# A change to a kernel

A Trainium2 kernel in raw Bass. Each change is traced through the code before it is run; then its result is given, and at the end why.

## The inputs

The reference program's inputs, by name, type and shape:

~~~text
x: float32 [16, 128, 128]
ctx_1024: float32 [16, 77, 128]
L0_attn_Wq: float32 [128, 128]
L0_attn_bq: float32 [128]
L0_attn_Wk: float32 [128, 128]
L0_attn_bk: float32 [128]
L0_attn_Wv: float32 [128, 128]
L0_attn_bv: float32 [128]
L0_attn_Wo: float32 [128, 128]
L0_attn_bo: float32 [128]
L0_attn_rel_table: float32 [129, 8]
L0_xattn_Wq: float32 [128, 1024]
L0_xattn_Wk: float32 [128, 1024]
L0_xattn_Wv: float32 [128, 1024]
L0_xattn_Wo: float32 [1024, 128]
L0_ffn_router_w: float32 [8, 128]
L0_ffn_router_b: float32 [8]
L0_ffn_experts_inter: float32 [7, 128, 512]
L0_ffn_experts_out: float32 [7, 512, 128]
L1_attn_q_w: float32 [128, 128]
L1_attn_k_w: float32 [128, 128]
L1_attn_v_w: float32 [128, 128]
L1_attn_Wq: float32 [16, 16, 8]
L1_attn_Wk: float32 [16, 16, 8]
L1_attn_g_w: float32 [256, 128]
L1_attn_g_b: float32 [256]
L1_attn_base_decay_logits: float32 [16, 16]
L1_attn_out_w: float32 [128, 128]
L1_attn_out_b: float32 [128]
L1_attn_ln_g: float32 [128]
L1_attn_ln_b: float32 [128]
L1_xattn_in_proj_weight: float32 [384, 128]
L1_xattn_in_proj_bias: float32 [384]
L1_xattn_out_proj_weight: float32 [128, 128]
L1_xattn_out_proj_bias: float32 [128]
L1_ffn_w1: float32 [512, 128]
L1_ffn_conv_w: float32 [512, 1, 3]
L1_ffn_conv_b: float32 [512]
L1_ffn_w2: float32 [128, 512]
~~~

## The kernel

This version passes the check below. Parts that the changes do not touch are left out, as marked.

~~~python
from contextlib import ExitStack
import numpy as np
import concourse.bass as bass
from concourse import mybir
F32 = mybir.dt.float32
BF16 = mybir.dt.bfloat16
U32 = mybir.dt.uint32
ALU = mybir.AluOpType
ACT = mybir.ActivationFunctionType
AX = mybir.AxisListType
P = 128
B = 16
C = 77
H = 16
# ... lines 15 to 18 left out
M = 2 * P - 1
RROW = H * M
E = 7
HID = 512
HC = HID // P
CAP = B * P // (E + 1)
SLOTS = E * CAP
R = 16
# ... lines 27 to 32 stand in the diff
PART_A = {"a0_wq": P, "a0_wk": P, "a0_wv": P, "a0_rel": 4 * P, "a0_rel_last": H,
          "a0_bv": P, "a0_bq": 1, "a0_bk": 1, "head8": 4}
PART_K = {"c0_wk": H * XH}
PART_B = {"c0_wv": H * XH, "a0_wo": P, "c0_wq": H * XH, "c0_wo": XC * P, "m_router": E + 1}
PART_L = {"a1_wqs": P, "a1_wk": P, "a1_wks": P, "a1_wv": P, "a1_wg": H * R, "a1_rq": 2 * P, "a1_rk": 2 * P,
          "a1_wo": P, "c1_wq": P, "c1_wk": P, "c1_wv": P, "c1_wo": P, "a1_wq": P}
PART_F = {"f_w1": HID, "f_w2": HC * P}
COLUMNS = {"c1_bq": 1, "c1_bk": 1, "a1_gb": 2, "a1_decay": 2}
# ... lines 41 to 59 left out
ORDER1 = {
    "pe": ("a_t2:1 a_t3:1 b_t1:-1 b_t2:-1 b_t3:-1 a_s:2 keys:2 b_q a_v:1 b_s0 b_s1 a_qkv:4 b_v0:-1 b_v1:-1 "
            "a_out:1 b_out:-1 rel_last:4 b_r:-2 v0 b_lg:-2 rel:4 b_x:1 a_t0:2 a_t1:2 r_rank:-3 b_t0").split(),
    "dve": ("a_t3 b_t1:-2 b_t3:-2 a_m0:1 b_qhi:-1 a_m1:1 b_m0:-1 b_m1:-1 b_l0:-1 b_m2:-1 b_l1:-1 b_l2:-1 a_div "
            "b_norm:-3 b_u0:-2 b_m3:-1 b_u1:-2 a_qkv:3 b_l3:-1 b_sum0:-1 a_add b_rec0:-1 a_st rel_last:3 "
            "b_add:-2 a_ag b_sum1:-1 a_ln r_p1:-4 r_n:-5 b_lg:-3 r_w:-19 r_a:-3 r_b:-4 b_st:-2 r_s:-3 r_p0:-3 "
            "b_rec1:-1 b_ag:-2 v0:-1 a_t1:1 r_rows:-4 r_c:-4").split(),
    "act": ("a_e0:4 b_qlo:2 a_e1:4 a_e2:4 a_v:3 a_qkv:6 b_e0:2 keys:4 b_e1:2 a_e3:4 b_e2:2 b_e3:2 b_r a_ln:3 "
            "v0:2 r_a rel0:6 rel1:6 b_x:3 rel2:6 rel3:6 a_t0:4 b_ln:1 b_t0:2 a_t2:4 b_t2:2").split(),
    "pool": "b_n0:1 b_n1:1 r_send:-9 rel_fill:5".split(),
    "sp": "load_rel:5 store_rel:6".split(),
}
UNTIL1 = 14
TAIL1 = {
    "pe": ("a_t0:12 a_t2:12 rel:14 b_x:13 v0:13 b_s0:12 b_t1:10 a_out:13 b_t2:9 r_rank:13 b_s1:13 r_rank:8 "
# ... lines 75 to 85 left out
            "a_v:11 a_v:12 b_x:10 a_t3:12 b_t0:12 keys:15").split(),
    "dve": ("r_rows:13 b_m3:10 r_w:9 b_t3:9 b_m2:12 b_l2:10 b_m0:12 a_st:11 b_add:11 b_u1:10 b_t3:10 b_u0:9 "
# ... lines 88 to 109 left out
            "a_t1:12 b_u0:11 r_rows:8 b_u1:11 b_ag:10 a_t3:12 r_w:6 b_norm:8").split(),
    "act": ("b_e0:12 b_t2:9 b_t2:10 b_e3:14 b_e3:10 b_t0:14 a_e3:12 b_qlo:10 a_t2:15 a_e0:12 a_qkv:15 a_t2:12 "
# ... lines 112 to 116 left out
            "b_x:15 a_ln:12 b_x:12 b_qlo:13 b_e1:13 a_ln:14 a_v:11 a_e3:13 b_e2:14 b_ln:14 a_e0:15 b_e3:12 "
            "v0:10 v0:15 b_qlo:12 r_a:15 b_ln:8 b_e1:12 b_t2:15 b_x:14 a_v:15 a_e2:15 keys:14 b_t2:13 b_e2:12 "
            "keys:15 a_e1:14 r_a:11 r_a:9 b_e1:10 a_e1:12 b_t2:12 b_ln:12 b_r:9 b_e0:14 a_ln:15 keys:12 a_v:12 "
            "b_t2:11 b_t0:12 b_t0:13 a_e2:12 b_t0:11 a_e2:13 b_e0:11 rel2:15 b_e0:13 b_t0:10 b_e2:11 a_ln:11 "
            "b_r:8").split(),
    "pool": ("rel_fill:14 r_send:5 b_n1:11 r_send:6 r_send:3 b_n0:15 b_n0:13 b_n1:15 r_send:7 r_send:4 r_send:8 "
            "rel_fill:15 b_n0:12 r_send:9 r_send:1 r_send:10 r_send:11 b_n1:13 r_send:12 b_n1:14 r_send:13 "
            "b_n0:14 b_n1:12 r_send:14 b_n0:11 r_send:15 r_send:0 r_send:2").split(),
# ... lines 125 to 132 stand in the diff
            "d_gate:2 d_q:2 e_m0:1 e_m1:1 e_m2:1 e_m3:1 d_k:2 d_m0:2 d_m1:2").split(),
    "act": ("e_e2 d_v:1 e_e3 c_ln:2 d_ln:1 e_v d_x:2 d_ln2:1 f_turn:-1 e_ln e_x:1 d_gates:2 e_q:1 f_ln:-1 f_x "
            "d_sig:2 e_nm:1 f_exp f_sig e_e0:1 e_e1:1").split(),
    "pool": "gather:2 e_res d_res:2 d_fade:2".split(),
    "sp": "f_store:2".split(),
}
BEGUN1 = dict.fromkeys(("a_qkv", "rel", "rel0", "rel1", "rel2", "rel3", "rel_last", "rel_fill"), 2)
BEGUN2 = {**dict.fromkeys(("c_s0", "c_s1", "c_st", "c_ag", "c_ln", "c_norm", "d_x", "d_qk", "d_gv", "d_gates", "d_gate",
                           "d_sig", "d_fade", "d_r0", "d_r1", "d_rope", "d_rank"), 1), "gather": 2}
def rounds(order, until=B + 24, tail=()):
    left = {}
    for i in range(-8, until):
        for entry in order:
# ... lines 146 to 154 left out
def decoder(nc, x_in, xT_in, cT_in, w_a, w_k, w_b, w_l, w_f, w_up, w_down, columns, rows, conv, consts, out,
            rel_dram, xg_dram, yg_dram):
    with ExitStack() as ctx:
        def sb(name, shape, dt=F32):
            return ctx.enter_context(nc.sbuf_tensor(name, shape, dt))
        def sem(name):
            return ctx.enter_context(nc.semaphore(name))
        bank = [ctx.enter_context(nc.psum_tensor(f"bank{i}", [P, 512], F32)) for i in range(8)]
# ... lines 163 to 246 left out
        w1e = rext[:, :, :].rearrange("p h m -> p (h m)")[:, 0:E * HID]
# ... lines 248 to 255 left out
        wconv = flat0[:, at:at + 3 * HID].rearrange("p (i n) -> p i n", i=3)
        at += 3 * HID
        scd = flat0[:, at:at + H * P].rearrange("p (h i) -> p h i", h=H)
# ... lines 259 to 263 left out
        qd = kbd[0][:, :, :].rearrange("p (c a) t -> p c a t", c=2)
        kd = kbd[1][:, 0:2, :]
# ... lines 266 to 269 left out
        hqT = oTb[:, 0:2, :].rearrange("p h i -> p (h i)").bitcast(BF16)
        xd = oTb[:, 2, :]
        y2, xb, xb2, xe = (oTb[:, i, :] for i in (3, 4, 5, 6))
        xTd, xTe, oTd, rbe, oTe, qe = oTa[:], xTb[:], xTr[:], rba[:], q[0][:], q[1][:]
        g = [[pTa[:, 3 * k + i, :] for i in range(3)] for k in range(2)]
        pTe = pTb
        dqm = rb[:, 0:4, :].rearrange("p (c a) t -> p c a t", c=2)
        dk, dq = rb[:, 4:6, :], rb[:, 6:8, :]
# ... lines 278 to 285 stand in the diff
        def strip(i):
            return slice(32 * i, 32 * i + 32)
        def half(i):
            return slice(64 * i, 64 * i + 64)
        def heads(v):
            return v.rearrange("p q (a c) -> p q a c", c=40)[:, :, :, 0:DH]
        def by_head(ap):
            return ap.rearrange("p (q a d) -> p q a d", q=4, a=4)
# ... lines 294 to 300 left out
        pre_pool, pre_act, pre_ones = sem("pre_pool"), sem("pre_act"), sem("pre_ones")
# ... lines 302 to 313 left out
        var, inv = ({k: sem(f"{k}_{n}") for k in "abcdDef"} for n in ("var", "inv"))
# ... lines 315 to 324 left out
        w_sum, w_mean, w_ready = (sem(n) for n in ("w_sum", "w_mean", "w_ready"))
        xb_ready = {k: sem(f"xb_{k}") for k in "de"}
        d_qk, d_gv, d_gate0, d_gate1, d_gate, d_faded, d_v, d_rope, d_rank, d_qkd, d_att, d_masked = (sem(n) for n in (
            "d_qk", "d_gv", "d_gate0", "d_gate1", "d_gate", "d_faded", "d_v", "d_rope", "d_rank", "d_qkd", "d_att",
            "d_masked"))
        f_xd, f_xT_ps, f_xT, f_h, f_e, f_e1, f_sig, f_hq, f_hT, f_hT_sb = (sem(n) for n in (
            "f_xd", "f_xT_ps", "f_xT", "f_h", "f_e", "f_e1", "f_sig", "f_hq", "f_hT", "f_hT_sb"))
        def need(eng, s, value):
            if value > 0:
                eng.wait_ge(s, value)
# ... lines 335 to 341 left out
        def _(sp):
# ... lines 343 to 374 left out
            sp.dma_start(cbias, conv[3:4].partition_broadcast(32)).then_inc(ld_conv, 16)
# ... lines 376 to 391 left out
        @block.gpsimd
        def _(pool):
            G = nc.gpsimd
            G.memset(ones[:], 1.0).then_inc(pre_ones, 1)
            G.memset(eps[:], EPS).then_inc(pre_ones, 1)
            for t in va:
                G.memset(t[:], 0.0).then_inc(pre_pool, 1)
            G.memset(nmb[:], 0.0).then_inc(pre_pool, 1)
# ... lines 400 to 407 stand in the diff
                pool.wait_ge(r_mid, 4 * t + 4)
                shape = [P, H, MAX_REL - 1]
                G.tensor_tensor(rext[:, :, 0:MAX_REL - 1], rext[:, :, MAX_REL - 1:MAX_REL].broadcast_to(shape),
                                ones[:, 0:1].unsqueeze(2).broadcast_to(shape), ALU.mult).then_inc(r_left, 1)
                pool.wait_ge(r_lastc, t + 1)
                if t == 0:
                    return
                shape = [P, H, MAX_REL]
                G.tensor_tensor(rext[:, :, MAX_REL - 1 + P:M], rl[:].unsqueeze(2).broadcast_to(shape),
# ... lines 417 to 420 left out
            for t in range(0, B, 4):
                G.tensor_tensor(x_all[:, t:t + 4, :], x_all[:, t:t + 4, :],
                                row("a0_bo").unsqueeze(1).broadcast_to([P, 4, P]), ALU.add).then_inc(xb_ready["d"], 1)
            rel_fill(1)
            def b_even_(j):
                def f(t):
                    pool.wait_ge(recips["b"], 2 * t + 1 + j)
                    part = slice(8 * j, 8 * j + 8)
                    G.tensor_tensor(pB[:, part, :], pB[:, part, :], recb[:, part].unsqueeze(2).broadcast_to([P, 8, C]),
                                    ALU.mult).then_inc(b_even, 1)
                return f
            def send(t):
# ... lines 433 to 435 left out
                for k in range(2):
                    G.indirect_dma_start(
# ... lines 438 to 441 left out
            def gather(t):
# ... lines 443 to 448 left out
                need(pool, var["c"], t - 2)
                for k in range(2):
                    G.indirect_dma_start(
                        out=g[k][t % 3], out_offset=None, in_=yg_dram if t else yg_dram[0:(E + 1) * P], in_offset=bass.IndirectOffsetOnAxis(
                            ap=of_slot[:, 2 * t + k:2 * t + k + 1], axis=0)).then_inc(ld_g[t % 3], 16)
            def d_res(t):
# ... lines 455 to 459 left out
                G.tensor_tensor(xb, x_all[:, t, :], row("a1_bo"), ALU.add).then_inc(xb_ready["d"], 1)
                G.tensor_tensor(xb2, x_all[:, t, :], row("a1_lnb"), ALU.add).then_inc(xb_ready["d"], 1)
            def e_res(t):
                pool.wait_ge(normed["D"], t + 1)
                need(pool, var["e"], t)
                G.tensor_tensor(xe, xD[t % 2], row("c1_bo"), ALU.add).then_inc(xb_ready["e"], 1)
            def d_fade(t):
                pool.wait_ge(d_gate, t + 1)
                G.tensor_tensor(eg, eg, dk, ALU.mult).then_inc(d_faded, 1)
            pool.wait_ge(ld_conv, 32)
            pool.wait_ge(w_ready, 2)
            G.tensor_tensor(wconv, wconv, fw[:, 0:HID].unsqueeze(1).broadcast_to([P, 3, HID]), ALU.mult
                            ).then_inc(w_ready, 1)
# ... lines 473 to 478 left out
        def _(pe):
            def mm(out_, lhsT, rhs, start=True, stop=True):
                return pe.matmul(out_, lhsT, rhs, start=start, stop=stop)
            def idle(b, n):
                for _ in range(n):
                    mm(bank[b][:, 0:2 * P], ones[:], k_sb[:, 0:2 * P])
# ... lines 485 to 495 left out
            def rel_scores(t):
# ... lines 497 to 500 left out
                need(pe, var["a"], t - 2)
                for i in range(4):
                    mm(bank[i][:], q[t % 3][strip(i), :], w("a0_rel")[strip(i), :]).then_inc(r_s, 1)
# ... lines 504 to 514 left out
            def a_scores(t):
# ... lines 516 to 519 left out
                for i in range(4):
                    mm(bank[i][:], q[t % 3][strip(i), :], kbd[t % 3][strip(i), :, :]).then_inc(scores["a"], 1)
            def a_turn(i):
                def f(t):
                    pe.wait_ge(exped["a"], 4 * t + i + 1)
                    if t + 2 < B:
                        pe.wait_ge(r_mid, 4 * (t + 2) + i + 1)
                    need(pe, oT_ready["a"], t)
                    need(pe, var["a"], t)
                    for a in range(4):
                        last = pe.transpose(bank[i][:, a * P:(a + 1) * P], sc[:, 4 * i + a, :], ident)
                    last.then_inc(a_turned, 1)
                return f
            def head_products(ps, v, pT, nk):
                for a in range(4):
                    for s in range(4):
                        mm(ps[strip(s), 0:P], v[0:nk, s, 32 * a:32 * a + 32], pT[0:nk, 4 * s + a, :],
                           start=(a == 0), stop=(a == 3))
            def head_sums(ps, pT, nk):
                for a in range(4):
                    for s in range(4):
                        last = mm(ps[strip(s), P:2 * P], const("onesband", 32 * a, 32 * a + 32)[0:nk, :],
# ... lines 542 to 574 left out
                def f(t):
                    pe.wait_ge(b_qhi if j else b_qlo, t + 1)
                    if j == 0:
                        need(pe, b_pT_act, 2 * t - 1)
                        need(pe, b_pT_dve, 2 * t - 1)
                    for c in range(4 * j, 4 * j + 4):
                        for i in range(2):
                            last = mm(bank[(4 if j else 6) + i][:, (c % 4) * C:(c % 4 + 1) * C], q0[half(i), c, :],
                                      k0[half(i), t, c, :])
                            if c % 4 == 3:
                                last.then_inc(scores["b"], 1)
                return f
            def b_turn(i):
                def f(t):
                    pe.wait_ge(b_even, 2 * t + 1 + i // 2)
                    if i == 0:
                        pe.wait_ge(v_lo, t + 1)
                        if t + 1 < B:
                            pe.wait_ge(xT_ready["a"], t + 2)
                    if i == 1:
                        need(pe, var["b"], t)
                    if i == 2:
                        pe.wait_ge(v_hi, t + 1)
                    if i == 3:
                        need(pe, lg_sb, t - 1)
                        if t - 3 in BATCH_AT and t + 1 < B:
                            pe.wait_ge(r_slots, 2 * sum(1 for b in BATCHES if b[1] <= t - 2) - 1)
                    for a in range(4):
                        last = pe.transpose(bank[(6, 7, 4, 5)[i]][0:C, a * P:(a + 1) * P], pB[:, 4 * i + a, :], ident)
                    last.then_inc(turned, 1)
                return f
            def less_max(ps, ready):
                for a in range(4):
                    for i in range(4):
                        last = mm(ps[i][0:C, a * P:(a + 1) * P], picksel[strip(i), a, :], nmT[strip(i), :],
# ... lines 610 to 614 left out
            def b_values(j):
                def f(t):
                    if t == B - 2 and j == 0:
                        idle(3, 6)
                    pe.wait_ge(b_pT_act, 2 * t + 1 + j)
                    pe.wait_ge(b_pT_dve, 2 * t + 1 + j)
                    if t + 1 < B:
                        pe.wait_ge(maxed["b"], 4 * (t + 1) + 1 + 2 * j)
                    for u in range(2):
                        for v in range(2):
                            for s in range(4):
                                h = 4 * (2 * j + u) + s
                                last = mm(bank[4 if j else 6][strip(s), (2 * u + v) * P:(2 * u + v + 1) * P],
                                          v0[0:C, h, 32 * v:32 * v + 32], pTb[0:C, at_key(h), :])
                    last.then_inc(values["b"], 1)
# ... lines 630 to 645 left out
            def b_r(t):
                if t == B - 1:
                    idle(3, 5)
# ... lines 649 to 656 left out
            def b_lg(t):
                if t == B - 2:
                    idle(3, 3)
                pe.wait_ge(xT_ready["b"], t + 1)
                mm(bank[5][:, P:P + E + 1], xTr[:], w("m_router")).then_inc(logits, 1)
            def rank(t):
# ... lines 663 to 666 left out
                if t >= B - 2:
                    idle(3, 5)
# ... lines 669 to 685 left out
            rel_last(0)
            rel_scores(0)
            keys(0, 12)
            a_qkv_(1)
            keys(12, 14)
            rel_last(1)
            rel_scores(1)
# ... lines 693 to 699 stand in the diff
                "b_x": b_x, "b_q": b_q_, "b_s0": b_scores(0), "b_s1": b_scores(1), **{f"b_t{i}": b_turn(i) for i in range(4)},
                "b_v0": b_values(0), "b_v1": b_values(1), "b_out": b_out,
                "v0": v0_, "b_r": b_r, "b_lg": b_lg, "r_rank": rank}, BEGUN1, UNTIL1, TAIL1["pe"])
            pe.wait_ge(ld_wl, 16)
            flat = cT[:, :, :].rearrange("p b j -> p (b j)")
            for i, (lo, hi) in enumerate(((0, 6), (6, 11), (11, 16))):
                mm(bank[i][:, 0:(hi - lo) * C], w("c1_wk"), flat[:, lo * C:hi * C]).then_inc(k0_ps, 1)
            idle(3, 15)
# ... lines 708 to 716 left out
            def m_up_(n):
# ... lines 718 to 721 left out
                for c in range(HC):
                    last = mm(bank[4 + n % 3][:, c * P:(c + 1) * P],
                              w1e[:, n % E * HID + c * P:n % E * HID + (c + 1) * P], xgT[:, n, :])
                last.then_inc(m_up, 1)
            def m_down_(n):
# ... lines 727 to 729 left out
                if n == 1:
                    pe.wait_ge(w_ready, 1)
                need(pe, m_y_dve if n % 2 else m_y_act, n // 2)
                for c in range(HC):
                    last = mm(bank[7 if n % 2 else 3][:, 0:P], hid[n % 4][:, c, :],
                              w2e[:, (n % E * HC + c) * P:(n % E * HC + c + 1) * P], start=(c == 0), stop=(c == HC - 1))
                last.then_inc(m_down, 1)
            def d_x(t):
                pe.wait_ge(normed["c"], t + 1)
                need(pe, var["d"], t)
# ... lines 740 to 746 stand in the diff
            def d_gv_(t):
                pe.wait_ge(xT_ready["c"], t + 1)
                need(pe, oT_ready["d"], t)
                mm(bank[2][:, 0:P], w("a1_wg", 0, P), xTd)
                mm(bank[2][:, P:2 * P], w("a1_wg", P, 2 * P), xTd)
                mm(bank[2][:, 2 * P:3 * P], xTd, w("a1_wv")).then_inc(d_gv, 1)
            def d_rank_(t):
                pe.wait_ge(d_rope, t + 1)
                for i, name in enumerate(("a1_rq", "a1_rk")):
                    for c in range(2):
# ... lines 757 to 779 stand in the diff
                pe.wait_ge(d_masked, 4 * t + 4)
                for a in range(4):
                    for s in range(4):
                        h = 4 * s + a
                        c, i, u = h // 8, h % 8 // 2, h % 2
                        last = mm(bank[2][strip(s), 0:P], vd[:, s, 32 * a:32 * a + 32], scd[:, 4 * i + 2 * c + u, :],
                                  start=(a == 0), stop=(a == 3))
                last.then_inc(values["d"], 1)
            def d_out(t):
                pe.wait_ge(oT_ready["d"], t + 1)
                mm(bank[0][:, 0:P], oTd, w("a1_wo")).then_inc(proj["d"], 1)
            def e_x(t):
# ... lines 792 to 794 left out
            def e_q_(t):
                if t == B - 1:
                    idle(1, 2)
                pe.wait_ge(xT_ready["D"], t + 1)
                mm(bank[3][:, P:2 * P], w("c1_wq"), xTe).then_inc(b_q, 1)
            def e_scores(t):
                pe.wait_ge(b_qlo, B + t + 1)
                need(pe, var["e"], t)
                pe.wait_ge(v_hi, B + t + 1)
                for i in range(4):
                    mm(bank[3 + i][:, 0:4 * C], qe[strip(i), :], k1bd[strip(i), :, t * C:(t + 1) * C]
                       ).then_inc(scores["b"], 1)
            def e_nm(t):
                pe.wait_ge(maxed["b"], 4 * (B + t) + 4)
                pe.transpose(bank[6][:, 3 * P:4 * P], nme[:], ident).then_inc(nm_ps, 1)
            def e_turn(t):
                pe.wait_ge(nm_sb, t + 1)
                for a in range(4):
                    for i in range(4):
                        mm(bank[3 + i][0:C, a * P:(a + 1) * P], k1bd[strip(i), a, t * C:(t + 1) * C], qe[strip(i), :],
                           start=(a == 0), stop=False)
            def e_inj(t):
                less_max(bank[3:7], turned)
            def e_values(t):
                if t == B - 1:
                    idle(1, 4)
# ... lines 821 to 823 left out
            def e_out(t):
                pe.wait_ge(oT_ready["e"], t + 1)
                mm(bank[4][:, 0:P], oTe, w("c1_wo")).then_inc(proj["e"], 1)
            def v1(t):
                pe.wait_ge(exped["b"], 4 * (B + t))
                mm(bank[5][0:C, 0:P], cT[:, t, :], w("c1_wv")).then_inc(v_ps, 1)
            def f_x(t):
                if t >= B - 2:
# ... lines 832 to 837 stand in the diff
                mm(bank[7][:], onesrow[:], cbrow[:], stop=False)
                for i in range(3):
                    last = mm(bank[7][:], xdT[:, i:i + P], wconv[:, i, :], start=False, stop=(i == 2))
                last.then_inc(f_h, 1)
            def f_turn(t):
                if t == B - 1:
                    idle(1, 9)
                pe.wait_ge(f_hq, t + 1)
# ... lines 846 to 848 left out
            def f_down(t):
# ... lines 850 to 856 left out
            for n in range(2 * E):
                if n + 2 < 2 * E:
                    m_up_(n + 2)
                m_down_(n)
                if n == 11:
                    d_x(0)
                if n == 12:
                    d_qk_(0)
                    d_gv_(0)
            d_rank_(0)
            pe.wait_ge(m_y_act, 7)
# ... lines 868 to 874 stand in the diff
        @block.scalar
        def _(act):
            A = nc.scalar
            A.dma_start(wk, w_k).then_inc(ld_keys, 16)
            A.dma_start(k_sb[:], consts).then_inc(ld_c, 16)
            A.dma_start(col_sb[:], columns).then_inc(ld_c, 16)
            A.dma_start(x_all[:], x_in).then_inc(ld_x, 16)
            A.dma_start(wb[:], w_b).then_inc(ld_wb, 16)
# ... lines 883 to 893 left out
                def f(t):
                    if i == 0:
                        need(act, st_rel, 16 * t)
                    act.wait_ge(r_s, 4 * t + i + 1)
                    A.activation(rext[:, 4 * i:4 * i + 4, MAX_REL - 1:MAX_REL - 1 + P],
                                 bank[i][:].rearrange("p (a r) -> p a r", a=4), ACT.Copy).then_inc(r_mid, 1)
# ... lines 900 to 911 left out
                def f(t):
                    act.wait_ge(maxed["a"], 4 * t + i + 1)
                    for h in range(4 * i, 4 * i + 4):
                        last = A.activation(sc[:, h, :], sc[:, h, :], ACT.Exp, bias=nmxa[:, h:h + 1], scale=-1.0)
                    last.then_inc(exped["a"], 1)
                return f
            def a_turn(i):
                def f(t):
                    act.wait_ge(a_turned, 4 * t + i + 1)
                    need(act, values["a"], t)
                    A.activation(pTa[:, 4 * i:4 * i + 4, :], bank[i][:].rearrange("p (a i) -> p a i", a=4), ACT.Copy
                                 ).then_inc(a_pT_act, 1)
                return f
            def head_recips(k, b, dst):
                def f(t):
                    act.wait_ge(values[k], t + 1)
                    step(A.activation(dst, bank[b][:, P:2 * P], ACT.Ln))
                    A.activation(dst, dst, ACT.Exp, scale=-1.0).then_inc(recips[k], 1)
                return f
            def deviation(k):
                def f(t):
                    act.wait_ge(var[k], t + 1)
                    step(A.activation(lnv[k][:], mv[k][:, 1:2], ACT.Ln, bias=eps[:]))
                    A.activation(rstd[k][:], lnv[k][:], ACT.Exp, scale=-0.5).then_inc(inv[k], 1)
                return f
            def copy_T(came, b, dst, ready, lo=0, base=0):
                def f(t):
                    act.wait_ge(came, base + t + 1)
                    A.activation(dst, bank[b][:, lo:lo + P], ACT.Copy).then_inc(ready, 1)
# ... lines 941 to 945 left out
                def f(t):
                    act.wait_ge(turned, 4 * (base + t) + i + 1)
                    A.activation(dst[0:C, 4 * i:4 * i + 4, :], bank[b][0:C, :].rearrange("p (a i) -> p a i", a=4),
                                 ACT.Exp).then_inc(exped["b"], 1)
                return f
            def b_exp(i):
                def f(t):
                    act.wait_ge(maxed["b"], 4 * t + i + 1)
                    part = pB[:, 4 * i:4 * i + 4, :]
                    A.activation(part, part, ACT.Exp).then_inc(exped["b"], 1)
                return f
            def b_turn(i):
                def f(t):
                    act.wait_ge(turned, 4 * t + i + 1)
                    need(act, values["b"], 2 * (t - 1) + 1 + i // 2)
                    A.activation(pTb[0:C, 4 * i:4 * i + 4, :], bank[(6, 7, 4, 5)[i]][0:C, :].rearrange(
                        "p (a i) -> p a i", a=4), ACT.Copy).then_inc(b_pT_act, 1)
# ... lines 963 to 977 left out
                key_chunk(n)
            a_q_(1)
            for n in range(12, 14):
                key_chunk(n)
            for i in range(4):
                rel_mid(i)(1)
            for n in range(14, 18):
# ... lines 985 to 991 stand in the diff
                "a_t0": a_turn(0), "a_t2": a_turn(2), "a_v": head_recips("a", 0, rba[:]), "a_ln": deviation("a"),
                "b_x": copy_T(xT_ps["a"], 6, xTb[:], xT_ready["a"]), "b_qlo": b_qlo_,
                **{f"b_e{i}": b_exp(i) for i in range(4)},
                "b_t0": b_turn(0), "b_t2": b_turn(2), "b_ln": deviation("b"), "v0": v0_,
                "b_r": copy_T(xT_ps["b"], 5, xTr[:], xT_ready["b"]), "r_a": route}, BEGUN1, UNTIL1, TAIL1["act"])
            dlo = C_AT["a1_decay"][0]
            step(A.activation(loglam[:], col_sb[:, dlo:dlo + 2], ACT.Exp, scale=-1.0))
# ... lines 999 to 1017 left out
            def d_gates(t):
                act.wait_ge(d_gv, t + 1)
# ... lines 1020 to 1024 left out
                A.activation(heads(vd), by_head(bank[2][:, 2 * P:3 * P]), ACT.Copy).then_inc(d_v, 1)
            def d_sig(t):
                act.wait_ge(d_gate1, t + 1)
                step(A.activation(eg, eg, ACT.Ln, bias=1.0))
                A.activation(eg, eg, ACT.Exp, scale=-1.0).then_inc(d_gate, 1)
# ... lines 1030 to 1032 left out
            def f_exp(t):
                act.wait_ge(f_h, t + 1)
                A.activation(he, bank[7][:], ACT.Exp, scale=-1.0).then_inc(f_e, 1)
            def f_sig_(t):
                act.wait_ge(f_e1, t + 1)
                step(A.activation(he, he, ACT.Ln, bias=1.0))
                A.activation(he, he, ACT.Exp, scale=-1.0).then_inc(f_sig, 1)
            def f_turn(t):
                act.wait_ge(f_hT, t + 1)
                A.activation(hqT, bank[7][:], ACT.Copy, bias=-ROUND).then_inc(f_hT_sb, 1)
            c_ln, d_x = deviation("c"), copy_T(xT_ps["c"], 0, xTd, xT_ready["c"])
# ... lines 1044 to 1046 left out
            for n in range(0, 2 * E, 2):
                if n + 2 < 2 * E:
                    m_hid(n + 2)
                if n == 12:
                    c_ln(0)
                    d_x(0)
                m_y(n)
            d_gates(0)
            d_sig(0)
            run(ORDER2["act"], {
                "c_ln": c_ln, "d_x": d_x, "d_gates": d_gates,
                "d_sig": d_sig, "d_v": copy_T(values["d"], 2, oTd, oT_ready["d"]), "d_ln": deviation("d"),
                "d_ln2": deviation("D"), "e_x": copy_T(xT_ps["D"], 3, xTe, xT_ready["D"]), "e_q": e_q_,
                "e_nm": copy_T(nm_ps, 6, nmTe[:], nm_sb, 3 * P),
                **{f"e_e{i}": exp_T(i, 3 + i, pTe, B) for i in range(4)}, "e_v": head_recips("e", 3, rbe),
                "e_ln": deviation("e"), "f_x": copy_T(f_xT_ps, 7, xdT[:, 1:P + 1], f_xT), "f_exp": f_exp,
                "f_sig": f_sig_, "f_turn": f_turn, "f_ln": deviation("f")}, BEGUN2)
        @block.vector
        def _(dve):
# ... lines 1066 to 1081 left out
            dve.wait_ge(pre_pool, 3)
# ... lines 1083 to 1096 left out
                def f(t):
                    if j == 0:
                        dve.wait_ge(ld_rel[t % 2], 32 * (t // 2 + 1))
                    for i in (2 * j, 2 * j + 1):
                        dve.wait_ge(scores["a"], 4 * t + i + 1)
                        for a in range(4):
                            h = 4 * i + a
                            last = V.tensor_tensor_reduce(
                                out=sc[:, h, :], in0=bank[i][:, a * P:(a + 1) * P], in1=rel[:, t % 2, h, :], scale=-1.0,
                                scalar=FAR, op0=ALU.add, op1=ALU.min, accum_out=nmxa[:, h:h + 1])
                        last.then_inc(maxed["a"], 1)
                return f
            def a_turn(i):
                def f(t):
                    dve.wait_ge(a_turned, 4 * t + i + 1)
                    need(dve, values["a"], t)
                    V.tensor_copy(pTa[:, 4 * i:4 * i + 4, :], bank[i][:].rearrange("p (a i) -> p a i", a=4)
                                  ).then_inc(a_pT_dve, 1)
                return f
            def divide(k, b, rec, dst):
                def f(t):
                    dve.wait_ge(recips[k], t + 1)
                    V.tensor_tensor(dst, bank[b][:, 0:P], rec, ALU.mult).then_inc(oT_ready[k], 1)
                return f
            def stats_(k):
                def f(t):
                    past(f"{k}_add", t)
                    keep(f"{k}_st", t, V.bn_stats(stats[k][:], y[k.lower()][:]))
                return f
            def moments(k):
                def f(t):
                    past(f"{k}_st", t)
                    V.bn_aggr(mv[k][:], stats[k][:]).then_inc(var[k], 1)
                return f
            def add(k, b, other):
                def f(t):
                    dve.wait_ge(proj[k], t + 1)
                    need(dve, normed["D" if k == "d" else k], t)
                    keep(f"{k}_add", t, V.tensor_tensor(y[k][:], bank[b][:, 0:P], other(t), ALU.add))
                return f
            def norm(k, dst, ready):
                def f(t):
                    dve.wait_ge(inv[k], t + 1)
                    V.tensor_scalar(dst(t), y[k][:], mv[k][:, 0:1], rstd[k][:, 0:1], ALU.subtract, ALU.mult
                                    ).then_inc(ready, 1)
                return f
            def a_norm(t):
                need(dve, var["b"], t - 2)
# ... lines 1145 to 1149 left out
                def f(t):
                    dve.wait_ge(scores["b"], 4 * (base + t) + i + 1)
                    V.tensor_reduce(nmb[:, 32 * i:32 * i + 4], bank[b][:, 0:4 * C].rearrange("p (a j) -> p a j", a=4),
                                    AX.X, ALU.max, negate=True).then_inc(maxed["b"], 1)
                return f
            def b_max(i):
                def f(t):
                    dve.wait_ge(scores["b"], 4 * t + i + 1)
                    keep(f"b_m{i}", t, V.tensor_reduce(
                        nmxb[:, 4 * i:4 * i + 4], bank[(6, 7, 4, 5)[i]][:, 0:4 * C].rearrange("p (a j) -> p a j", a=4),
                        AX.X, ALU.max, negate=True))
                return f
            def b_less(i):
                def f(t):
                    past(f"b_m{i}", t)
                    need(dve, turned, 4 * (t - 1) + i + 1)
                    V.tensor_tensor(pB[:, 4 * i:4 * i + 4, :], bank[(6, 7, 4, 5)[i]][:, 0:4 * C].rearrange(
                        "p (a j) -> p a j", a=4), nmxb[:, 4 * i:4 * i + 4].unsqueeze(2).broadcast_to([P, 4, C]), ALU.add
                        ).then_inc(maxed["b"], 1)
                return f
            def b_sum(j):
                def f(t):
                    dve.wait_ge(exped["b"], 4 * t + 2 + 2 * j)
                    keep(f"b_sum{j}", t, V.tensor_reduce(sumb[:, 8 * j:8 * j + 8], pB[:, 8 * j:8 * j + 8, :], AX.X, ALU.add))
                return f
            def b_recips(j):
                def f(t):
                    past(f"b_sum{j}", t)
                    need(dve, b_even, 2 * (t - 1) + 1 + j)
                    V.reciprocal(recb[:, 8 * j:8 * j + 8], sumb[:, 8 * j:8 * j + 8]).then_inc(recips["b"], 1)
                return f
            def b_turn(i):
                def f(t):
                    dve.wait_ge(turned, 4 * t + i + 1)
                    need(dve, values["b"], 2 * (t - 1) + 1 + i // 2)
                    V.tensor_copy(pTb[0:C, 4 * i:4 * i + 4, :], bank[(6, 7, 4, 5)[i]][0:C, :].rearrange(
                        "p (a i) -> p a i", a=4)).then_inc(b_pT_dve, 1)
                return f
            def b_out(j):
                def f(t):
                    dve.wait_ge(values["b"], 2 * t + j + 1)
                    V.tensor_copy(oTb[:, 4 * j:4 * j + 4, :], bank[4 if j else 6][:].rearrange(
                        "p (c i) -> p c i", c=4)).then_inc(oT_ready["b"], 1)
# ... lines 1193 to 1213 left out
            def r_soft(t):
                if t not in BATCH_AT:
                    return
                lo, hi, n, nth = batch(t)
                part, rows_ = slice(lo, hi), slice(0, n)
                dve.wait_ge(r_exp, nth)
# ... lines 1220 to 1222 left out
            def r_pick_(k):
                def f(t):
                    if t not in BATCH_AT:
                        return
                    lo, hi, n, nth = batch(t)
                    part, rows_ = slice(lo, hi), slice(0, n)
                    rev = const("rev").unsqueeze(1).broadcast_to([P, n, E + 1])
                    past("r_p0" if k else "r_s", t)
                    left = r_ok[:, rows_, :] if k else lg[:, part, :]
                    step(V.tensor_reduce(topw[:, k, part], left, AX.X, ALU.max))
                    step(V.tensor_tensor(r_t[:, rows_, :], left, wide(topw[:, k, part], n), ALU.is_equal))
                    step(V.tensor_tensor(r_t[:, rows_, :], r_t[:, rows_, :], rev, ALU.mult))
                    step(V.tensor_reduce(r_c1[:, rows_], r_t[:, rows_, :], AX.X, ALU.max))
                    last = V.tensor_tensor(one_hot[:, k, part, :], rev, wide(r_c1[:, rows_], n), ALU.is_equal)
                    if k == 0:
                        step(last)
                        last = V.scalar_tensor_tensor(out=r_ok[:, rows_, :], in0=one_hot[:, 0, part, :], scalar=-2.0,
                                                      in1=left, op0=ALU.mult, op1=ALU.add)
                    keep(f"r_p{k}", t, last)
                return f
            def r_both(t):
                if t not in BATCH_AT:
                    return
                lo, hi, n, nth = batch(t)
# ... lines 1247 to 1252 left out
            def r_count(t):
                if t not in BATCH_AT:
                    return
                lo, hi, n, nth = batch(t)
                if nth == len(BATCHES):
                    return
                dve.wait_ge(r_pick, nth)
                step(V.tensor_reduce(r_u8[:], picked[:, lo:hi, :].rearrange("p s e -> p e s"), AX.X, ALU.add))
                V.tensor_tensor(cum[:, nth, :], cum[:, nth - 1, :], r_u8[:], ALU.add).then_inc(r_cum, 1)
            def r_rows(t):
                if t not in BATCH_AT:
                    return
                lo, hi, n, nth = batch(t)
# ... lines 1266 to 1268 left out
                dve.wait_ge(r_rank, nth)
                dve.wait_ge(r_pick, nth)
# ... lines 1271 to 1273 left out
                at = mark(V.tensor_tensor(r_slot[:, rows_, :], ranks, each("base"), ALU.add))
# ... lines 1275 to 1281 left out
            def r_slots_(t):
                if t not in BATCH_AT:
                    return
                lo, hi, n, nth = batch(t)
# ... lines 1286 to 1295 left out
            def r_pass(t):
                if t not in BATCH_AT:
                    return
                lo, hi, n, nth = batch(t)
                part = slice(lo, hi)
                dve.wait_ge(r_slots, 2 * nth - 1)
# ... lines 1302 to 1306 left out
                V.scalar_tensor_tensor(out=wpass[:, part], in0=r_u[:, 0, part], scalar=1.0, in1=r_u[:, 1, part],
                                       op0=ALU.add, op1=ALU.add).then_inc(r_slots, 1)
            a_kv_(0)
            rel_last(0)
            dve.wait_ge(r_lastc, 1)
            dve.wait_ge(pre_ones, 1)
            V.tensor_tensor(rext[:, :, MAX_REL - 1 + P:M], rl[:].unsqueeze(2).broadcast_to([P, H, MAX_REL]),
                            ones[:, 0:1].unsqueeze(2).broadcast_to([P, H, MAX_REL]), ALU.mult).then_inc(r_right, 1)
# ... lines 1315 to 1321 stand in the diff
            run(ORDER1["dve"], {
                "a_qkv": a_kv_, "rel_last": rel_last, "a_m0": a_max(0), "a_m1": a_max(1), "a_t1": a_turn(1),
                "a_t3": a_turn(3), "a_div": divide("a", 0, rba[:], oTa[:]),
                "a_add": add("a", 1, lambda t: x_all[:, t, :]), "a_st": stats_("a"), "a_ag": moments("a"), "a_ln": a_norm,
                "b_qhi": b_qhi_, **{f"b_m{i}": b_max(i) for i in range(4)},
                **{f"b_l{i}": b_less(i) for i in range(4)},
                "b_t1": b_turn(1), "b_t3": b_turn(3), "b_sum0": b_sum(0), "b_sum1": b_sum(1), "b_rec0": b_recips(0), "b_rec1": b_recips(1),
                "b_u0": b_out(0), "b_u1": b_out(1), "b_add": add("b", 7, lambda t: x1[t % 3][:]),
# ... lines 1330 to 1333 left out
            for i, (lo, hi) in enumerate(((0, 6), (6, 11), (11, 16))):
# ... lines 1335 to 1341 left out
            step(V.tensor_reduce(wabs[:, 0:1], fw[:, 0:HID], AX.X, ALU.add, apply_absolute_value=True))
            V.tensor_reduce(wabs[:, 1:2], fw[:, HID:2 * HID], AX.X, ALU.add, apply_absolute_value=True).then_inc(w_sum, 1)
# ... lines 1344 to 1356 left out
            def mean_sizes():
                dve.wait_ge(w_mean, 1)
                V.tensor_scalar(wmean[:], bank[7][:, 0:2], 1.0 / (P * HID), 1e-5, ALU.mult, ALU.max).then_inc(w_ready, 1)
                dve.wait_ge(w_ready, 1)
                step(V.reciprocal(wscale[:], wmean[:]))
            def ternary(i):
                part = fw[:, i * HID:(i + 1) * HID]
# ... lines 1364 to 1367 left out
                else:
                    V.tensor_scalar(w2q, part, -1.0, None, ALU.max).then_inc(w_ready, 1)
            def decay():
                dve.wait_ge(pre_act, 1)
                for c in range(2):
                    for a in range(2):
                        V.tensor_scalar(dqm[:, c, a, :], dq[:, c, :], const("head16", a, a + 1), None, ALU.mult)
                step(V.tensor_scalar(dk, dk, DH ** -0.5, None, ALU.mult))
            def bias_parts():
                dve.wait_ge(ld_conv, 32)
                step(V.tensor_scalar(cbias, cbias, const("third", 0, 1)[0:32, :], None, ALU.mult))
                for i in (1, 2):
# ... lines 1380 to 1386 stand in the diff
            def c_s0(t):
                if t % 4 == 2 and t + 2 < B:
                    pass_by(t + 2)
                dve.wait_ge(ld_g[t % 3], 32 * (t // 3 + 1))
                need(dve, normed["c"], t)
                keep("c_s0", t, V.scalar_tensor_tensor(out=y["c"][:], in0=g[0][t % 3], scalar=gate[:, 0, t:t + 1],
                                                       in1=x_all[:, t, :], op0=ALU.mult, op1=ALU.add))
            def c_s1(t):
                past("c_s0", t)
                keep("c_add", t, V.scalar_tensor_tensor(out=y["c"][:], in0=g[1][t % 3], scalar=gate[:, 1, t:t + 1],
                                                        in1=y["c"][:], op0=ALU.mult, op1=ALU.add))
            def d_turned(i):
                def f(t):
                    dve.wait_ge(d_qk, t + 1)
                    need(dve, d_rope, t)
                    dst, table = ((t1, "cos"), (t2, "sin"))[i]
                    keep(f"d_r{i}", t, V.tensor_tensor(dst, bank[1][:, i * 2 * P:(i + 1) * 2 * P].rearrange(
                        "p (a t) -> p a t", a=2), const(table).unsqueeze(1).broadcast_to([P, 2, P]), ALU.mult))
                return f
            def d_rope_(t):
                past("d_r0", t, "d_r1")
                V.tensor_tensor(qk, t1, t2, ALU.add).then_inc(d_rope, 1)
            def d_queries(t):
                dve.wait_ge(d_rank, t + 1)
                V.tensor_tensor(qd, bank[0][:, 0:2 * P].rearrange("p (c t) -> p c t", c=2).unsqueeze(2)
                                .broadcast_to([P, 2, 2, P]), dqm, ALU.mult).then_inc(d_qkd, 1)
            def d_keys(t):
                dve.wait_ge(d_rank, t + 1)
# ... lines 1415 to 1424 stand in the diff
            def d_out(t):
                dve.wait_ge(xb_ready["d"], 4 + 2 * t + 2)
                add("d", 0, lambda t: xb)(t)
            def d_n0(t):
                dve.wait_ge(inv["d"], t + 1)
                keep("d_n0", t, V.scalar_tensor_tensor(out=y2, in0=y["d"][:], scalar=mv["d"][:, 0:1], in1=row("a1_lng"),
                                                       op0=ALU.subtract, op1=ALU.mult))
# ... lines 1432 to 1439 left out
            def e_out(t):
                dve.wait_ge(xb_ready["e"], t + 1)
                add("e", 4, lambda t: xe)(t)
            def v1(t):
# ... lines 1444 to 1446 left out
            def amount(k, c0, i):
                def f(t):
                    if i == 0:
                        if k == "f_i":
                            dve.wait_ge(normed["e"], t + 1)
                            need(dve, f_xd, t)
                        else:
                            past("f_silu", t)
                        ins = V.tensor_reduce(scol[:, c0:c0 + 1], xE[t % 2][:] if k == "f_i" else fs, AX.X, ALU.max,
                                              apply_absolute_value=True)
                    elif i == 1:
                        past(f"{k}0", t)
                        ins = V.tensor_scalar(scol[:, c0 + 1:c0 + 2], scol[:, c0:c0 + 1], 1e-5, 1.0 / QMAX, ALU.max,
                                              ALU.mult)
                    else:
                        past(f"{k}1", t)
                        ins = V.reciprocal(scol[:, c0 + 2:c0 + 3], scol[:, c0 + 1:c0 + 2])
                    keep(f"{k}{i}", t, ins)
# ... lines 1465 to 1472 left out
            def f_silu(t):
                dve.wait_ge(f_sig, t + 1)
                keep("f_silu", t, V.tensor_tensor(fs, bank[7][:], he, ALU.mult))
            def f_q3(t):
                past("f_q2", t)
                V.tensor_scalar(ftmp, fs, scol[:, 5:6], ROUND, ALU.mult, ALU.add).then_inc(f_hq, 1)
            def f_q4(t):
                past("f_q1", t)
                keep("f_q4", t, V.tensor_scalar(scol[:, 6:7], scol[:, 4:5], wmean[:, 1:2], None, ALU.mult))
            def f_down(t):
# ... lines 1483 to 1493 left out
            def f_clamp(t):
# ... lines 1495 to 1503 left out
            for n in range(1, 2 * E, 2):
# ... lines 1505 to 1516 left out
                if n == 9:
                    c_s0(0)
                    c_s1(0)
# ... lines 1520 to 1524 left out
            run(ORDER2["dve"], {
                "c_s0": c_s0, "c_s1": c_s1, "c_norm": c_norm, "d_gate": d_gate_, "f_clamp": f_clamp,
                "d_r0": d_turned(0), "d_r1": d_turned(1), "d_rope": d_rope_, "d_q": d_queries, "d_k": d_keys,
                **{f"d_m{i}": d_mask(i) for i in range(4)}, "d_add": d_out, "d_n0": d_n0, "d_n1": d_n1, "d_norm": d_norm,
                **{f"e_m{i}": row_max(i, 3 + i, B) for i in range(4)}, "e_div": divide("e", 3, rbe, oTe), "e_add": e_out,
                "e_norm": norm("e", lambda t: xE[t % 2][:], normed["e"]), "v1": v1,
                **{f"f_i{i}": amount("f_i", 0, i) for i in range(3)}, "f_i3": f_i3, "f_i4": f_i4, "f_silu": f_silu,
                **{f"f_q{i}": amount("f_q", 3, i) for i in range(3)}, "f_q3": f_q3, "f_q4": f_q4, "f_add": f_down,
# ... lines 1533 to 1558 left out
def kernel(**inputs):
# ... lines 1560 to 1610 left out
    arrays = {
# ... lines 1612 to 1615 left out
        "w_down": by_rows(g["L0_ffn_experts_out"].reshape(E * HID, P)),
        "columns": np.concatenate([cols[k] for k in COLUMNS], axis=1),
        "rows": np.concatenate([rws[k] for k in ROWS]),
        "conv": np.concatenate([g["L1_ffn_conv_w"].reshape(HID, 3).T, g["L1_ffn_conv_b"].reshape(1, HID)], axis=0),
# ... lines 1620 to 1631 left out
~~~

## The check

Each version is built for the chip and then run in the instruction-level simulator with its race detector on. The run must end, and the outputs must be finite and agree with the reference within bounds. A version can fail by a data race, a semaphore race, a deadlock, NaN or inf, wrong values, a read of memory that it has not written, or a refusal by the build. The simulator fills memory that was never written with NaN and refuses most reads of bytes that still belong to an earlier tile.

## Change 1, to the kernel above

~~~diff
--- before.py
+++ after.py
@@ -27,6 +27,7 @@
 MID = P // 2
 EPS = 1e-5
 EXP_MAX = 1e18
+D_BANKS = ((3, 7), (0, 1), (1, 2), (2, 0))
 FAR = 3e38
 ROUND = 1.5 * 2.0 ** 23
 QMAX = 127.0
@@ -125,8 +126,8 @@
     "sp": "load_rel:15 store_rel:14 load_rel:14 store_rel:15".split(),
 }
 ORDER2 = {
-    "pe": ("v1 f_turn:-2 e_out:-1 d_qk:1 e_x d_gv:1 f_down:-2 e_q d_rank:1 f_x:-1 e_s f_up:-1 e_nm d_s01:1 "
-            "e_st d_s3:1 e_inj d_v:1 d_out:1 e_v d_x:2").split(),
+    "pe": ("v1 f_turn:-2 e_out:-1 d_qk:1 e_x d_gv:1 f_down:-2 e_q d_rank:1 e_s e_nm d_s:1 "
+            "e_st f_x:-1  e_inj f_up:-1 d_v:1 d_out:1 e_v d_x:2").split(),
     "dve": ("f_clamp:-1 d_m2:1 d_m3:1 f_silu:-1 c_s0:2 f_q0:-1 c_s1:2 c_st:2 c_ag:2 f_q1:-1 d_add:1 f_q2:-1 "
             "d_st:1 d_ag:1 c_norm:2 f_q3:-1 f_q4:-1 d_n0:1 d_n1:1 D_st:1 D_ag:1 e_div v1:1 d_norm:1 e_add e_st "
             "e_ag d_r1:2 e_norm d_r0:2 f_i0 d_rope:2 f_i1 f_add:-1 f_i2 f_st:-1 f_i3 f_ag:-1 f_i4 f_norm:-1 "
@@ -278,8 +279,8 @@
         ve, vd = va[0:2], va[2]
         nme, nmTe = nmb, nmT
         xE, xD = x1[0:2], [pTa[:, 6 + i, :] for i in range(2)]
-        onesrow = sb("onesrow", [32, P], BF16)
-        cbrow = sb("cbrow", [32, HID], BF16)
+        onesrow = sb("onesrow", [P, P], BF16)
+        cbrow = sb("cbrow", [P, HID], BF16)
         cbias = scd[0:32, 0:4, :].rearrange("p h t -> p (h t)")
         cpart = scd[0:32, 4:6, :].rearrange("p h t -> p (h t)").bitcast(BF16)
         scol = sb("scol", [P, 8])
@@ -400,8 +401,9 @@
             G.memset(cum[:, 0, :], 0.0).then_inc(pre_pool, 1)
             G.memset(xdT[:], 0.0).then_inc(pre_pool, 1)
             G.memset(onesrow[:], 1.0).then_inc(pre_pool, 1)
+            G.memset(cbrow[:], 0.0).then_inc(pre_pool, 1)
             G.memset(sc[:], 0.0).then_inc(pre_pool, 1)
-            pool.wait_ge(pre_pool, 8)
+            pool.wait_ge(pre_pool, 9)
             G.dma_start(xg_dram[0:SLOTS].rearrange("(n p) d -> p n d", p=P), sc[:, 0:2 * E, :]).then_inc(st_zero, 16)
             G.dma_start(yg_dram[0:P], sc[:, 0, :]).then_inc(st_zero, 16)
             def rel_fill(t):
@@ -693,7 +695,7 @@
             keys(14, 18)
             pe.wait_ge(ld_c, 48)
             pe.wait_ge(pre_ones, 2)
-            pe.wait_ge(pre_pool, 8)
+            pe.wait_ge(pre_pool, 9)
             run(ORDER1["pe"], {
                 "a_qkv": a_qkv_, "rel": rel_scores, "rel_last": rel_last,
                 "keys": last_keys, "a_s": a_scores, **{f"a_t{i}": a_turn(i) for i in range(4)}, "a_v": a_values, "a_out": a_out,
@@ -740,7 +742,7 @@
                 pe.transpose(bank[0][:, 0:P], x_all[:, t, :], ident).then_inc(xT_ps["c"], 1)
             def d_qk_(t):
                 pe.wait_ge(xT_ready["c"], t + 1)
-                need(pe, d_masked, 4 * t)
+                need(pe, d_masked, 4 * t - 2)
                 for i, name in enumerate(("a1_wq", "a1_wk", "a1_wqs", "a1_wks")):
                     last = mm(bank[1][:, i * P:(i + 1) * P], w(name), xTd)
                 last.then_inc(d_qk, 1)
@@ -757,23 +759,17 @@
                         last = mm(bank[0][:, (2 * i + c) * P:(2 * i + c + 1) * P], w(name, c * P, (c + 1) * P),
                                   qk[:, i, :])
                 last.then_inc(d_rank, 1)
-            def d_s01(t):
+            def d_scores(t):
                 if t == 0:
                     idle(6, 8)
                 pe.wait_ge(d_qkd, 2 * t + 2)
                 pe.wait_ge(d_v, t + 1)
+                need(pe, var["f"], t - 2)
                 for c in range(2):
-                    for i, b in enumerate((1, 2, 0)):
+                    for i, b in D_BANKS:
                         last = mm(bank[b][:, c * 2 * P:(c + 1) * 2 * P], kd[strip(i), c, :], qd[strip(i), c, :, :])
                         if c:
                             last.then_inc(d_att, 1)
-            def d_s3(t):
-                if t == 0:
-                    idle(6, 1)
-                pe.wait_ge(d_masked, 4 * t + 1)
-                for c in range(2):
-                    last = mm(bank[1][:, c * 2 * P:(c + 1) * 2 * P], kd[strip(3), c, :], qd[strip(3), c, :, :])
-                last.then_inc(d_att, 1)
             def d_values(t):
                 if t == 0:
                     idle(6, 1)
@@ -832,6 +828,8 @@
                     idle(1, 6 if t == B - 1 else 2)
                 pe.wait_ge(f_xd, t + 1)
                 need(pe, var["f"], t)
+                if t + 2 < B:
+                    pe.wait_ge(d_masked, 4 * (t + 2) + 1)
                 pe.transpose(bank[7][:, 0:P], xd, ident).then_inc(f_xT_ps, 1)
             def f_up(t):
                 pe.wait_ge(f_xT, t + 1)
@@ -868,7 +866,7 @@
             pe.wait_ge(m_y_dve, 7)
             pe.wait_ge(w_ready, 4)
             run(ORDER2["pe"], {
-                "d_x": d_x, "d_qk": d_qk_, "d_gv": d_gv_, "d_rank": d_rank_, "d_s01": d_s01, "d_s3": d_s3,
+                "d_x": d_x, "d_qk": d_qk_, "d_gv": d_gv_, "d_rank": d_rank_, "d_s": d_scores,
                 "d_v": d_values, "d_out": d_out, "e_x": e_x, "e_q": e_q_, "e_s": e_scores, "e_nm": e_nm,
                 "e_st": e_turn, "e_inj": e_inj, "e_v": e_values, "e_out": e_out, "v1": v1, "f_x": f_x, "f_up": f_up,
                 "f_turn": f_turn, "f_down": f_down}, BEGUN2)
@@ -985,7 +983,7 @@
                 key_chunk(n)
             act.wait_ge(ld_c, 48)
             act.wait_ge(pre_ones, 2)
-            act.wait_ge(pre_pool, 8)
+            act.wait_ge(pre_pool, 9)
             run(ORDER1["act"], {
                 "keys": last_keys,
                 "a_qkv": a_q_, **{f"rel{i}": rel_mid(i) for i in range(4)}, **{f"a_e{i}": a_exp(i) for i in range(4)},
@@ -1315,7 +1313,7 @@
             a_kv_(1)
             rel_last(1)
             dve.wait_ge(ld_c, 48)
-            dve.wait_ge(pre_pool, 8)
+            dve.wait_ge(pre_pool, 9)
             V.tensor_scalar(ngb[:], col_sb[:, C_AT["a1_gb"][0]:C_AT["a1_gb"][1]], -1.0, None, ALU.mult)
             dve.wait_ge(xb_ready["d"], 4)
             dve.wait_ge(st_zero, 32)
@@ -1380,7 +1378,7 @@
                     step(V.tensor_copy(cpart, cbias))
                     step(V.scalar_tensor_tensor(out=cbias, in0=cpart, scalar=const("third", i, i + 1)[0:32, :], in1=cbias,
                                                 op0=ALU.mult, op1=ALU.add))
-                V.tensor_copy(cbrow[:], cbias).then_inc(w_ready, 1)
+                V.tensor_copy(cbrow[0:32, :], cbias).then_inc(w_ready, 1)
             def pass_by(t):
                 step(V.tensor_tensor(x_all[:, t:t + 4, :], x_all[:, t:t + 4, :],
                                      wpass[:, t:t + 4].unsqueeze(2).broadcast_to([P, 4, P]), ALU.mult))
@@ -1415,10 +1413,11 @@
                 dve.wait_ge(d_faded, t + 1)
                 V.tensor_tensor(kd, bank[0][:, 2 * P:4 * P].rearrange("p (c t) -> p c t", c=2), eg, ALU.mult
                                 ).then_inc(d_qkd, 1)
-            def d_mask(i):
-                def f(t):
-                    dve.wait_ge(d_att, 4 * t + i + 1)
-                    V.tensor_tensor(scd[:, 4 * i:4 * i + 4, :], bank[(1, 2, 0, 1)[i]][:].rearrange(
+            def d_mask(nth):
+                i, b = D_BANKS[nth]
+                def f(t):
+                    dve.wait_ge(d_att, 4 * t + nth + 1)
+                    V.tensor_tensor(scd[:, 4 * i:4 * i + 4, :], bank[b][:].rearrange(
                         "p (a t) -> p a t", a=4), const("causal").unsqueeze(1).broadcast_to([P, 4, P]), ALU.mult
                         ).then_inc(d_masked, 1)
                 return f
~~~

### Trace

**Step 1. The hunks in order.**
- `D_BANKS` adds (strip, bank) pairs (3,7), (0,1), (1,2), (2,0).
- `ORDER2["pe"]`: `d_s01`, `d_s3` become one `d_s:1`. `f_x:-1` moves from before `e_s` to after `e_st`, and `f_up:-1` to after `e_inj`.
- `onesrow`, `cbrow` grow from 32 to 128 partitions.
- Pool gains `G.memset(cbrow[:], 0.0)` on `pre_pool`. The waits on 8 become 9 on Pool, PE, ACT and DVE.
- `d_qk_`: `d_masked` threshold 4t becomes 4t-2.
- `d_scores` writes banks 7, 1, 2, 0, counts `d_att`, and waits on `var["f"]` t-2.
- PE `f_x` gains a wait on `d_masked` 4(t+2)+1.
- The PE `run` table maps `d_s` to `d_scores`.
- `bias_parts` writes `cbrow[0:32, :]`.
- `d_mask(nth)` takes strip and bank from `D_BANKS`.

**Step 2. Enlarged rows.** `onesrow` and `cbrow` have the same free size as before (256 and 1024 bytes per partition), and a narrow tensor reserves its bytes on all partitions anyway, so space does not change. The product in `mm(bank[7][:], onesrow[:], cbrow[:], stop=False)` now contracts over 128 rows. Rows 32 to 127 of `cbrow` are zero from the memset and rows 0 to 31 come from `bias_parts`, so the sum is unchanged. Is the memset ordered before the write by DVE? DVE passes `dve.wait_ge(pre_pool, 9)` before its first run, and `bias_parts` sits among the later functions. The count becomes 8 + 1 = 9 and every printed wait of 8 has become 9. The early `dve.wait_ge(pre_pool, 3)` comes before the added increment in Pool's order. No fault appears here.

**Step 3. Strips and masks.** `d_scores` issues for c=1 strips 3, 0, 1, 2 with one `d_att` each, so `d_att` reaches 4t+1 for bank 7, 4t+2 for bank 1, 4t+3 for bank 2 and 4t+4 for bank 0. `d_mask(nth)` waits on 4t+nth+1, reads that bank, and writes `scd[:, 4 * i:4 * i + 4, :]` with the strip number. `d_values` reads `scd[:, 4 * i + 2 * c + u, :]`, by strip, after all four. Matmuls complete in program order, so the counts match the banks.

**Step 4. `d_qk_` and bank 1.** `d_qk_(t)` overwrites bank 1. Mask nth=1 of t-1 reads it and brings `d_masked` to 4(t-1)+2 = 4t-2. The new threshold is exactly that. Bank 2 is overwritten by `d_gv_(t)`, which waits on `oT_ready["d"]` t, after `d_values(t-1)`, itself after all masks. Bank 0 is next written by the `d_x` or `d_out` path: PE's own `d_values(t)` wait on 4t+4 comes before both.

**Step 5. Bank 7 shared with f.** PE round i holds `f_down`(i-2), `d_s`(i+1), `f_x`(i-1), `f_up`(i-1). `d_s`(i+1) needs `var["f"]` ≥ i-1, meaning moments of f(i-2), which follow the add that reads the `f_down` result. Then `f_x`(i-1) waits on `d_masked` ≥ 4(i+1)+1, which is mask nth=0 of i+1, the reader of bank 7. The data are guarded in both directions.

**Step 6. Does the moved `f_x` still agree with ACT's order?** Entries carry the offset of t from the round: later pipeline stages have smaller offsets, as `d_s:1`, `e_st`, `f_x:-1`, `f_turn:-2` show. The body of `rounds` is partly left out, but no other sign gives a sensible chain, since `f_turn` would otherwise run ahead of `f_x`.

ACT's list is unchanged: `f_ln:-1 f_x d_sig:2 e_nm:1 f_exp ...`. In ACT round 0, in queue order: `f_x`(0), `d_sig`(2), `e_nm`(1).

PE's list in round 1: `e_s`(1), `e_nm`(1), `d_s`(2), `e_st`(1), `f_x`(0). In the earlier version `f_x`(0) stood in front of `e_s`(1).

**Step 7. Waits for these entries.**
- ACT `f_x`(0) is `copy_T(f_xT_ps, 7, xdT[:, 1:P + 1], f_xT)`, whose `act.wait_ge(came, base + t + 1)` needs `f_xT_ps` ≥ 1. The printed increment is in PE `f_x`(0), in PE round 1.
- PE `e_st`(1) has `pe.wait_ge(nm_sb, t + 1)`, so `nm_sb` ≥ 2. That comes from ACT `e_nm`(1), behind ACT `f_x`(0).
- PE `f_x`(0) is behind PE `e_st`(1).

This closes a cycle: ACT `f_x`(0) → PE `f_x`(0) → PE `e_st`(1) → ACT `e_nm`(1) → ACT `f_x`(0).

**Step 8. An earlier stop on the same loop.** PE `d_s`(2) needs `d_qkd` ≥ 6. That takes DVE `d_k`(2), which waits on `d_faded` ≥ 3. Pool `d_fade`(2) waits on `d_gate` ≥ 3, and `d_gate` comes from ACT `d_sig`(2), also behind ACT `f_x`(0). `BEGUN2` exempts only t=0 of `d_sig`, so nothing has run it earlier. PE thus stops at `d_s`(2), before even `e_st`(1). The new wait in `f_x`(0), `d_masked` ≥ 9, asks for mask nth=0 of t=2 and hence the same `d_sig`(2), a third closure.

**Step 9. Can one queue overtake?** ACT is strict FIFO and a wait in its stream holds what follows. TensorE only pulls weight loads ahead; its matmuls keep program order. Neither `f_x` nor `d_sig` can jump. In the old order PE `f_x`(0) needed only `f_xd` ≥ 1 and `var["f"]`, so it released ACT before `d_s01`(2).

**Step 10. Rest of the f moves.** `f_up`(0) waits on `f_xT`, also from ACT `f_x`(0), so it never starts. DVE stops at `d_k`(2), and the remaining queues run dry. No race precedes this on the printed lines.

**Step 11. Weighing.** The banks, counts and masks are consistent, and the bank 7 guards are sound. The cycle is certain on every schedule, in the first rounds of the second phase, since it consists of queue order and semaphore thresholds alone. The forecast is a run that stops with PE at `d_s`(2), ACT at `f_x`(0), Pool at or before `d_fade`(2) and DVE at or before `d_k`(2).

Verdict before the run: it deadlocks (chance of passing: 4 in 100).

### Result

The version deadlocked.

~~~text
DeadlockException: Deadlock detected!
simulate(): machine quiescent with 25 timeline(s) still parked — deadlock:
  core 0 I-11313: parked on SemWait { wait: SyncWait { sync_type: semaphore, id: 237, ant_name: Some("d_faded"), wait_mode: sem_ge_imm, wait_value: Some(3), wait_reg: None }, receive_overhead_ns: 7 }
  core 0 I-223: parked on SemWait { wait: SyncWait { sync_type: semaphore, id: 192, ant_name: Some("f_normed"), wait_mode: sem_ge_imm, wait_value: Some(1), wait_reg: None }, receive_overhead_ns: 0 }
  core 0 I-4727: parked on SemWait { wait: SyncWait { sync_type: semaphore, id: 241, ant_name: Some("d_qkd"), wait_mode: sem_ge_imm, wait_value: Some(6), wait_reg: None }, receive_overhead_ns: 12 }
  core 0 I-563: parked on SemWait { wait: SyncWait { sync_type: semaphore, id: 236, ant_name: Some("d_gate"), wait_mode: sem_ge_imm, wait_value: Some(3), wait_reg: None }, receive_overhead_ns: 35 }
[cut]
~~~

## Trying a fix

Steps 7 and 8 found it: DVE's `d_faded` 3, PE's `d_qkd` 6 and Pool's `d_gate` 3 all await `d_sig`(2), queued behind ACT `f_x`(0). With PE's new list kept, the repair must put ACT's `f_x` behind both `d_sig` and `e_nm`, because that list has `f_x` behind `d_s` and `e_st`.

~~~diff
--- before.py
+++ after.py
@@ -133,6 +133,6 @@
             "e_ag d_r1:2 e_norm d_r0:2 f_i0 d_rope:2 f_i1 f_add:-1 f_i2 f_st:-1 f_i3 f_ag:-1 f_i4 f_norm:-1 "
             "d_gate:2 d_q:2 e_m0:1 e_m1:1 e_m2:1 e_m3:1 d_k:2 d_m0:2 d_m1:2").split(),
-    "act": ("e_e2 d_v:1 e_e3 c_ln:2 d_ln:1 e_v d_x:2 d_ln2:1 f_turn:-1 e_ln e_x:1 d_gates:2 e_q:1 f_ln:-1 f_x "
-            "d_sig:2 e_nm:1 f_exp f_sig e_e0:1 e_e1:1").split(),
+    "act": ("e_e2 d_v:1 e_e3 c_ln:2 d_ln:1 e_v d_x:2 d_ln2:1 f_turn:-1 e_ln e_x:1 d_gates:2 e_q:1 f_ln:-1 "
+            "d_sig:2 e_nm:1 f_x f_exp f_sig e_e0:1 e_e1:1").split(),
     "pool": "gather:2 e_res d_res:2 d_fade:2".split(),
     "sp": "f_store:2".split(),
~~~

ACT now serves `d_sig`(2) and `e_nm`(1) before it waits for PE `f_x`(0), so both loops open. `f_exp` still follows `f_x`, and PE's `f_up` needs only `f_xT`, so `e_e0` and `e_e1` are not cut off. No count or space changes. The remaining risk is a wait in a left-out line, or a bank 7 race that the deadlock hid; the printed guards look complete. Chance of passing: 88 in 100.

The patched version passed the check.

The pass confirms that ACT's order was the fault and that no second one was hidden behind it in the simulator; the patched version was not run on a chip. The patch cures the fault and keeps the whole change. It gives up ACT's `f_x` standing before `d_sig:2` and `e_nm:1`, an order that PE's new list cannot serve. Moving PE's `f_x` back before `d_s:1` would clash with its new wait on `d_masked`.

## Why change 1 failed

The rule is that queue order and semaphore thresholds together must form no cycle. It rests on the code's order lists and waits; the Trainium skill's TensorE and PSUM pages make ScalarE strict FIFO and TensorE matmuls program-ordered, so a chip would hang too (not run). Before the change, PE issued `f_x:-1` ahead of `e_s` and `d_s01:1`, which released ACT.

The trace in hindsight. The forecast was right. Step 8 decided it, and its stopping points for PE, Pool and DVE fit the message. Step 7's path through `e_st`(1) also closes, but PE never gets that far, as step 8 says. The repair had to open that path too, and it does by placing `e_nm:1` before `f_x`.

Step 6 read the offsets as t = round + offset with the body of `rounds` partly left out; the printed waits for t=2 fit that reading. The bank, mask and `pre_pool` counts of steps 2 to 5 recount correctly; the patched version keeps those lines, so its pass supports them in the simulator only. ACT's own parked instruction remains unseen.

To carry over. When an entry moves later in one engine's static order, list what the other engines queue behind its consumer, and check that neither the entries now in front of the moved entry nor its own waits need any of those.
